# A change to a kernel

A Trainium2 kernel in raw Bass for eight cores. Each change is traced through the code before it is run; then its result is given, and at the end why.

## The inputs

From the reference program:

~~~python
kernel_name = 'mk_recurrent_d1_jaxref_2048_e0c6b1'
~~~

The reference program's inputs, by name, type and shape, before any split over the cores:

~~~text
L0_attn_feat_patch: float32 [8, 2048, 2048]
L0_attn_ln_w: float32 [2048]
L0_attn_ln_b: float32 [2048]
L0_attn_in_proj_W: float32 [96, 2048]
L0_attn_conv_w: float32 [96, 1, 3]
L0_attn_conv_b: float32 [96]
L0_attn_x_proj_W: float32 [38, 96]
L0_attn_dt_proj_W: float32 [96, 6]
L0_attn_dt_proj_b: float32 [96]
L0_attn_A_log: float32 [96, 16]
L0_attn_D_param: float32 [96]
L0_attn_out_proj_W: float32 [2048, 96]
L0_ffn_w1: float32 [5632, 2048]
L0_ffn_w2: float32 [2048, 5632]
L0_ffn_w3: float32 [5632, 2048]
~~~

## The kernel

This version passes the check below. Parts that the changes do not touch are left out, as marked.

~~~python
import numpy as np
from contextlib import ExitStack
import concourse.bass as bass
import concourse.mybir as mybir
from concourse.bass_utils import run_bass_kernel_spmd
F32 = mybir.dt.float32
BF16 = mybir.dt.bfloat16
I16 = mybir.dt.int16
F8 = mybir.dt.float8e4
AF = mybir.ActivationFunctionType
ALU = mybir.AluOpType
AXX = mybir.AxisListType.X
L = 2048
C = 2048
H = 5632
D = 96
NST = 16
RK = 6
EPS = 1e-5
NT = L // 128
NCC = C // 128
HB = 512
NHB = H // HB
NK2 = H // 128
EARLY = 5
WN = float(H * C)
NSTG = 4
# ... lines 28 to 33 stand in the diff
U3 = len(UNITS)
for _hb in range(EARLY, NHB):
    for _t in range(NT):
        UNITS += [("a", _hb, _t), ("b", _hb, _t)]
NU = len(UNITS)
UI = {u: i for i, u in enumerate(UNITS)}
# ... lines 40 to 60 stand in the diff
    _put(D1, ("d", "1", 0, _q))
_m3 = [("m", "3", b, q) for b in range(1, NHB) for q in range(4)]
_m3 += [("d", "3", 0, q) for q in range(4)]
_q1 = [("q", "1", hb, q) for hb in range(1, EARLY) for q in range(4)]
_free = [u for u in range(75) if not (u % 16 in (2, 5, 8, 11) and u < 64)]
_pick = {_free[(i * (len(_free) - 1)) // 43] for i in range(44)}
for _u in range(75):
    if _u % 16 in (2, 5, 8, 11) and _u < 64:
        _put(AFTER[_u], _q1.pop(0))
    elif _u in _pick:
        _put(AFTER[_u], _m3.pop(0))
U_SUM3 = 75
U_FIN3 = 77
U_QD3 = 77
# ... lines 75 to 86 stand in the diff
for _hb in range(EARLY, NHB):
    _q = [("q", m, _hb + 1, q) for m in "13" for q in range(4)] if _hb + 1 < NHB else []
    for _t in range(NT):
        _w = AFTER[UI[("b", _hb, _t)]]
        if _q and _t in (0, 1, 3, 4, 6, 7, 9, 10):
            _put(_w, _q.pop(0))
        if _hb < EARLY + 3:
            _n = 1 if _m2 and _t < 15 else 0
            for _ in range(_n):
                _put(_w, _m2.pop(0))
        elif _hb < NHB - 1:
            _n = 1 if _t >= 1 and len(_q2) > (30 if _hb == NHB - 3 else 15) else 0
            for _ in range(_n):
                _put(_w, _q2.pop(0))
        elif 1 <= _t <= 8:
            for _ in range(2):
                if _q2:
# ... lines 104 to 116 stand in the diff
MPASS["1"] = _n
for _p in D1:
    _n += 1
    PASS_DONE[_p] = _n
    QORD[_p] = len(QORD)
for _u in range(NU):
    for _p in AFTER[_u]:
# ... lines 124 to 131 left out
    if _u == U_QD3:
        for _p in D3:
            _n += 1
            PASS_DONE[_p] = _n
            QORD[_p] = len(QORD)
# ... lines 137 to 145 stand in the diff
SPILL_P = {QPIECE[("2", k, 0)]: k for k in SPILL}
SPILL_SLOT = {s: [p for p in SPILL_P if p % NSTG == s] for s in range(NSTG)}
def qx_home(k):
# ... lines 149 to 156 stand in the diff
EXP_AT = {}
for _s in range(2 * NST):
    _u = U_SC0 + SCD * _s - 2
    if _u >= U3 - 2 and (_s - (U3 - U_SC0) // SCD) % 2 == 1:
        _u -= SCD
    EXP_AT.setdefault(_u, []).append(_s)
def build_core_program():
    nc = bass.Bass("TRN2", target_bir_lowering=False)
    dr = {}
    def din(name, shp, dt=F32, kind="ExternalInput"):
        dr[name] = nc.dram_tensor(name, list(shp), dt, kind=kind).ap()
    din("x", (L, C))
# ... lines 169 to 175 stand in the diff
    din("Alog", (D, NST))
    din("Dp", (D, 1))
    din("convw", (D, 3))
    din("convb", (D, 1))
    din("dtb", (D, 1))
    din("lnw", (128, NCC))
    din("lnb", (128, NCC))
    din("out", (L, C), kind="ExternalOutput")
    din("h_scr", (L, H), kind="Internal")
# ... lines 185 to 189 left out
    SB = lambda n, shp, dt=F32: es.enter_context(nc.sbuf_tensor(n, list(shp), dt))
    SEM = lambda n: es.enter_context(nc.semaphore(n))
    qx = SB("qx", (128, NT * C), BF16)
    wq = SB("wq", (128, 4 * 8192), F8)
    stg = SB("stg", (128, NSTG * 2048))
    i16 = SB("i16", (128, 2 * 2048), I16)
    sh = SB("sh", (128, 6 * HB))
    yb = SB("yb", (D, L))
    at = SB("at", (128, 46 * 256))
    ident = SB("ident", (128, 128))
# ... lines 200 to 215 stand in the diff
    r12c = SB("r12c", (128, NT))
    axc = SB("axc", (128, NT))
    tc1 = SB("tc1", (128, NT))
    szc = SB("szc", (128, NT))
    sxi = SB("sxi", (128, NT))
    sx1 = SB("sx1", (128, NT))
    sx3 = SB("sx3", (128, NT))
    hsq = SB("hsq", (128, NT))
    hsd = SB("hsd", (128, NT))
    hst = SB("hst", (128, 2 * NT))
    th = SB("th", (128, 16))
    convw_c = lambda j: sm[0:D, j:j + 1]
    convb_c = sm[0:D, 3:4]
    dtb_c = sm[0:D, 4:5]
    Dp_c = sm[0:D, 5:6]
    bvec_c = sm[0:D, 6:7]
    one_c = sm[0:D, 7:8]
    eps_c = sm[:, 8:9]
    eps2_c = sm[:, 9:10]
    carry_c = sm[0:D, 10:11]
# ... lines 236 to 240 left out
    def mcol(p):
        kind, m, b, q = PIECES[p]
        i = WS[m] * NK2 + (b if m == "2" else 4 * b + q)
# ... lines 244 to 250 stand in the diff
    qbb = lambda t: sh[:, (t % 3) * 1024:(t % 3 + 1) * 1024].bitcast(BF16)
    dump = i16[:, 0:2048].bitcast(BF16)
    stg_s = lambda p: stg[:, (p % NSTG) * 2048:(p % NSTG + 1) * 2048]
# ... lines 254 to 262 stand in the diff
    dA = lambda s: at[0:D, 16 * KB + (s % 3) * HL:16 * KB + (s % 3 + 1) * HL]
# ... lines 264 to 271 stand in the diff
    HT = [at2[:, 0:NK2 * 128], wq2[:, 8192:8192 + NK2 * 128]]
    outproj_sb = at[0:D, 11 * KB:19 * KB]
    qx8 = qx[:].bitcast(F8)
    def w2c(k):
        if k < N_AT:
            return at8[:, 19 * 1024 + k * 2048:19 * 1024 + (k + 1) * 2048]
        if k < N_AT + N_WQ:
            i = k - N_AT
# ... lines 280 to 282 left out
    xo = lambda t: wqf[:, (t % 2) * 2048:(t % 2 + 1) * 2048]
    gg = lambda v: sh[:, (v % 3) * HB:(v % 3 + 1) * HB]
    rr = lambda v: sh[:, (3 + v % 3) * HB:(4 + v % 3) * HB]
# ... lines 286 to 297 stand in the diff
    s_zt = SEM("s_zt")
    s_zev = SEM("s_zev")
    s_qt = SEM("s_qt")
    s_qev = SEM("s_qev")
    s_ip = SEM("s_ip")
    s_ipe = SEM("s_ipe")
# ... lines 304 to 318 stand in the diff
    s_pje = SEM("s_pje")
    s_bcs = SEM("s_bcs")
    s_sp = SEM("s_sp")
    s_du = SEM("s_du")
# ... lines 323 to 335 left out
    s_g = SEM("s_g")
# ... lines 337 to 339 left out
    NCST = 10
    def bank_wait(eng, i):
# ... lines 342 to 346 left out
        elif UNITS[k][0] == "a":
            eng.wait_ge(s_ea, AORD[UNITS[k]] + 1)
        else:
            eng.wait_ge(s_eb, BORD[UNITS[k]] + 1)
    blk_ctx = nc.Block("main")
# ... lines 352 to 365 stand in the diff
            elif o < NP:
                sy.wait_ge(s_pc, PASS_DONE[o])
            else:
                sy.wait_ge(s_pc, PASS_END + (o - NP) + 1)
        def load_piece(p):
            kind, m, b, q = PIECES[p]
            if p >= NSTG:
                slot_wait(p - NSTG)
            src = dr["w2T"][b] if m == "2" else wsrc[m][b, q]
            sy.dma_start(out=stg_s(p), in_=src).then_inc(s_stg[p % NSTG], 16)
        def load_h(t, j):
            n = 4 * t + j
# ... lines 378 to 385 stand in the diff
        def turn_h(t, j):
            n = 4 * t + j
            sy.wait_ge(s_q2, NQ + n + 1)
            if t >= 2 and j == 0:
                sy.wait_ge(s_mf, 4 * (t - 2) + 4)
            sy.dma_start_transpose(
# ... lines 392 to 394 left out
            ).then_inc(s_ht[n % 2], 16)
        def load_x(t):
            if t >= 2:
# ... lines 398 to 406 stand in the diff
            for p in AFTER[u]:
                load_piece(p)
            kind, hb, t = UNITS[u]
            if u == U3 + 64:
                sy.wait_ge(s_ya, 2 * NST)
                sy.dma_start(out=outproj_sb, in_=dr["outprojT"][:]).then_inc(s_op, 16)
            if kind == "b" and hb == NHB - 1 and t >= 8:
# ... lines 414 to 421 left out
        sy.wait_ge(s_mm, NU)
# ... lines 423 to 431 left out
                    if t + 2 < NT:
                        load_h(t + 2, j)
        for i in range(2):
# ... lines 435 to 443 stand in the diff
        g.drain()
        g.tensor_single_scalar(ident[:], iob, 0.0, ALU.is_equal)
# ... lines 446 to 454 stand in the diff
            g.wait_ge(s_zt, 4 * (t - 4) + 4)
# ... lines 456 to 468 stand in the diff
                g.wait_ge(s_bcs, 16)
                g.wait_ge(s_du, 1)
            if s >= 2:
                g.wait_ge(s_yp, s - 1)
                g.wait_ge(s_ya, s - 1)
            g.dma_start(out=Bn(s), in_=dr["bc_scr"][n:n + 1, half(s)]
                        .to_broadcast([D, HL])).then_inc(s_bl[s % 2], 16)
            g.dma_start(out=Cn(s), in_=dr["bc_scr"][NST + n:NST + n + 1, half(s)]
                        .to_broadcast([D, HL])).then_inc(s_cl[s % 2], 16)
        def add_y(s):
            g.wait_ge(s_yp, s + 1)
            g.tensor_tensor(yb[:, half(s)], yb[:, half(s)], Cn(s), ALU.add
# ... lines 481 to 505 stand in the diff
                g.tensor_tensor(Bn(s), Bn(s), du[:, half(s)], ALU.mult
                                ).then_inc(s_bm, 1)
                if s >= 1:
                    add_y(s - 1)
                if s + 1 < 2 * NST:
                    load_bc(s + 1)
            if u == U_SC0 + SCD * 2 * NST:
                add_y(2 * NST - 1)
            if u >= 1:
                for p in AFTER[u - 1]:
                    if p in SPILL_P:
                        g.wait_ge(s_q2, QORD[p] + 1)
                        g.dma_start(out=dr["w2q_scr"][SPILL_P[p]], in_=stg8(p)
                                    ).then_inc(s_w2s[p % NSTG], 16)
            if kind == "b" and hb == NHB - 1 and t == 0:
                for i in range(NSTG):
                    g.wait_ge(s_w2s[i], 16 * len(SPILL_SLOT[i]))
# ... lines 523 to 528 stand in the diff
                                    ).then_inc(s_w2l, 16)
        for v in range(4 * NT):
            t, cb = v // 4, v % 4
            g.wait_ge(s_ev, v + 1)
            g.dma_start(out=dr["out"][t * 128:(t + 1) * 128, cb * 512:(cb + 1) * 512],
# ... lines 534 to 544 stand in the diff
                    pe.wait_ge(s_fold, 1)
                if g >= 2:
                    pe.wait_ge(s_ipe, g - 1)
            pe.wait_ge(s_zev, 16 * g + 12 + b + 1)
            for c in range(4 * b, 4 * b + 4):
                ins = pe.matmul(ps[6 + g % 2][0:D, :], inproj_sb[:, c * D:(c + 1) * D],
                                zT[:, c, :], start=(c == 0), stop=(c == NCC - 1))
            ins.then_inc(s_ip, 1)
        def turn_q(t):
            pe.wait_ge(s_qb, t + 1)
            for b in range(2):
# ... lines 556 to 558 left out
                for c in range(8):
                    ins = pe.transpose(bk[:, c * 128:(c + 1) * 128],
                                       qbb(t)[:, (8 * b + c) * 128:(8 * b + c + 1) * 128],
                                       identb[:])
                ins.then_inc(s_qt, 1)
        pe.wait_ge(s_gset, 1)
        for t in range(NT):
            pe.wait_ge(s_zn, t + 1)
            for b in range(4):
                if t % 4 == 0 and t > 0:
                    in_proj(t // 4 - 1, b)
                if t >= 1:
                    pe.wait_ge(s_zev, 4 * (t - 1) + b + 1)
                for c in range(4):
                    cc = 4 * b + c
                    ins = pe.transpose(ps[b][:, c * 128:(c + 1) * 128],
                                       xt(t)[:, cc * 128:(cc + 1) * 128], ident[:])
# ... lines 576 to 581 stand in the diff
        def mean_total(i, m):
            pe.wait_ge(s_msum, i)
            pe.matmul(ps[6][:, 0:1], onesm[:], wcol(m), start=True, stop=True
# ... lines 585 to 588 left out
        pe.wait_ge(s_zev, 4 * NT)
        for u in range(NU):
            kind, hb, t = UNITS[u]
            m = "1" if kind == "a" else "3"
            bank_wait(pe, u)
            for c in range(NCC):
                if t == 0 and c % 4 == 0:
                    pe.wait_ge(s_q2, QORD[QPIECE[(m, hb, c // 4)]] + 1)
                ins = pe.matmul(bank(u)[:], qx[:, t * C + c * 128:t * C + (c + 1) * 128],
                                wq_s((m, hb))[:, c * HB:(c + 1) * HB],
                                start=(c == 0), stop=(c == NCC - 1))
            ins.then_inc(s_mm, 1)
            if U_PJ <= u < U_PJ + 4:
                j = u - U_PJ
                cols = slice(j * 512, (j + 1) * 512)
                if j == 0:
# ... lines 605 to 626 stand in the diff
        for v in range(4 * NT):
            t, cb = v // 4, v % 4
            cols = slice(cb * 512, (cb + 1) * 512)
# ... lines 630 to 633 left out
            pe.matmul(ps[6 + v % 2][:], yb[:, t * 128:(t + 1) * 128], outproj_sb[:, cols],
# ... lines 635 to 639 left out
            if v == 0:
                pe.wait_ge(s_q2, NQ)
                pe.wait_ge(s_w2l, 16 * N_SP)
            for k in range(NK2):
                ins = pe.matmul(bank(NU + v)[:], HT[t % 2][:, k * 128:(k + 1) * 128],
                                w2c(k)[:, cols], start=(k == 0), stop=(k == NK2 - 1))
# ... lines 646 to 666 stand in the diff
            v.drain()
            v.tensor_scalar(axc[:, c1], axc[:, c1], tc1[:, c1], EPS, ALU.mult, ALU.max)
            v.drain()
            v.reciprocal(szc[:, c1], axc[:, c1])
            v.tensor_single_scalar(sxi[:, c1], axc[:, c1], 1.0 / 127.0, ALU.mult)
            v.drain()
            v.tensor_scalar(szc[:, c1], szc[:, c1], tc1[:, c1], 127.0, ALU.mult, ALU.mult)
            v.drain()
            if t >= 3:
                v.wait_ge(s_qt, 2 * (t - 3) + 2)
# ... lines 677 to 708 stand in the diff
            if m == "2":
                v.tensor_single_scalar(w2h_c, winv(m), 1.0 / 127.0, ALU.mult)
            else:
                v.tensor_single_scalar((sx1 if m == "1" else sx3)[:], sxi[:], winv(m),
                                       ALU.mult)
            v.reciprocal(wscale(m), winv(m))
            v.drain()
            v.tensor_copy(th[:, 10:11], wscale(m)).then_inc(s_thr, 1)
        def dual_sum(p):
            v.wait_ge(s_stg[p % NSTG], 16 * (p // NSTG + 1))
            v.tensor_reduce(mcol(p), stg_s(p), AXX, ALU.add, apply_absolute_value=True)
        def clip_piece(p):
            kind, m, b, q = PIECES[p]
            n = QORD[p]
            v.wait_ge(s_pc, PASS_DONE[p])
            if m == "2":
                dst = stg8(p) if p in SPILL_P else w2c(b)
                if b == 0:
                    v.wait_ge(s_ya, 2 * NST)
                if b in QX_DIR:
                    v.wait_ge(s_mm, UI[("b", NHB - 1, qx_home(b)[0])] + 1)
            else:
                dst = wq_s((m, b))[:, q * 2048:(q + 1) * 2048]
                i = WIDX[(m, b)]
# ... lines 733 to 739 stand in the diff
            c1 = slice(t, t + 1)
            mx = hst[:, t:t + 1]
            v.drain()
            v.tensor_reduce(mx, hmx[:, t * NHB:(t + 1) * NHB], AXX, ALU.max)
            v.drain()
            v.tensor_scalar(mx, mx, sx3[:, c1], EPS, ALU.mult, ALU.max)
            v.drain()
            v.reciprocal(hst[:, NT + t:NT + t + 1], mx)
            v.tensor_single_scalar(hsd[:, c1], mx, w2h_c, ALU.mult)
            v.drain()
            v.tensor_scalar(hsq[:, c1], hst[:, NT + t:NT + t + 1], sx3[:, c1], 127.0,
                            ALU.mult, ALU.mult).then_inc(s_hc, 1)
        def h_cast(n):
# ... lines 753 to 778 stand in the diff
                        h_cast(t - 10)
            if u >= 1:
                for p in AFTER[u - 1]:
                    if PIECES[p][0] == "q":
                        clip_piece(p)
                    elif PIECES[p][0] == "d":
                        dual_sum(p)
            if u == U_QD3 + 1:
# ... lines 787 to 811 stand in the diff
                v.tensor_single_scalar(spt[:, j * 512:(j + 1) * 512], ps[6 + j % 2][0:D, :],
                                       dtb_c, ALU.add).then_inc(s_pje, 1)
            if u == U_DU:
# ... lines 815 to 823 stand in the diff
                v.wait_ge(s_ex, s + 1)
                v.drain()
                v.tensor_tensor_scan(Bn(s), dA(s), Bn(s), 0.0 if s % 2 == 0 else carry_c,
                                     ALU.mult, ALU.add).then_inc(s_sc, 1)
                v.drain()
                if s % 2 == 0:
                    v.tensor_copy(carry_c, Bn(s)[:, HL - 1:HL])
                v.wait_ge(s_cl[s % 2], 16 * (s // 2 + 1))
                v.tensor_tensor(Cn(s), Bn(s), Cn(s), ALU.mult).then_inc(s_yp, 1)
        for n in (6, 7):
            h_cast(n)
        for w in range(4 * NT):
            t, cb = w // 4, w % 4
            c1 = slice(t, t + 1)
            cols = slice(cb * 512, (cb + 1) * 512)
# ... lines 839 to 847 stand in the diff
            v.drain()
            v.wait_ge(s_g, w + 1)
            v.tensor_tensor(rr(w), rr(w), gg(w), ALU.mult)
            v.drain()
            v.tensor_tensor(xo(t)[:, cols], rr(w), xo(t)[:, cols], ALU.add).then_inc(s_ev, 1)
            if 1 <= t < NT - 1 and cb in (0, 1):
                for j in (2 * cb, 2 * cb + 1):
                    h_cast(4 * (t + 1) + j)
    @blk.scalar
# ... lines 857 to 874 stand in the diff
                sc.activation(qx[:, t * C + b * 1024:t * C + (b + 1) * 1024],
                              ps[4 + b][:].bitcast(BF16), AF.Copy).then_inc(s_qev, 1)
        def sum_piece(p):
            sc.wait_ge(s_stg[p % NSTG], 16 * (p // NSTG + 1))
            sc.activation(stg_s(p), stg_s(p), AF.Abs, accum_out=mcol(p)).then_inc(s_pc, 1)
        def scale_piece(p):
            n = QORD[p]
            sc.wait_ge(s_stg[p % NSTG], 16 * (p // NSTG + 1))
# ... lines 883 to 886 left out
        def h_piece(n):
            t = n // 4
            p = NP + n
            sc.wait_ge(s_stg[p % NSTG], 16 * (p // NSTG + 1))
# ... lines 891 to 893 left out
                sc.wait_ge(s_ht[n % 2], 16 * ((n - 2) // 2 + 1))
            else:
# ... lines 896 to 909 stand in the diff
        for p in D1:
            scale_piece(p)
        for u in range(NU):
            kind, hb, t = UNITS[u]
            if u == U2B:
                sc.preload_act_table_set("exp_and_others")
            if u == U3:
                sc.preload_act_table_set("silu_and_others")
# ... lines 918 to 929 stand in the diff
                for s in EXP_AT[u]:
                    if s == 0:
                        sc.wait_ge(s_du, 1)
                    if s >= 3:
                        sc.wait_ge(s_sc, s - 2)
                    sc.activation(dA(s), delta[:, half(s)], AF.Exp,
                                  scale=A_sb[:, s // 2:s // 2 + 1]).then_inc(s_ex, 1)
                if u >= U3:
                    sc.preload_act_table_set("silu_and_others")
            for p in AFTER[u]:
                if PIECES[p][0] == "m":
                    sum_piece(p)
                elif PIECES[p][0] == "q":
# ... lines 943 to 958 stand in the diff
                sc.activation(spt, spt, AF.Abs)
                sc.activation(A_sb[:], A_sb[:], AF.Copy, scale=-1.0)
                sc.drain()
                sc.activation(spt, spt, AF.Exp, scale=-1.0)
                sc.drain()
                sc.activation(spt, spt, AF.Ln, bias=one_c).then_inc(s_sp, 1)
                sc.preload_act_table_set("silu_and_others")
            if kind == "b" and hb == NHB - 1 and t >= 9:
                h_piece(t - 9)
        h_piece(7)
        for w in range(4 * NT):
            t, cb = w // 4, w % 4
            sc.wait_ge(s_mf, w + 1)
            if w == 0:
                sc.wait_ge(s_eb, NT * NHB)
            if w >= 3:
                sc.wait_ge(s_ev, w - 2)
            sc.activation(gg(w), bank(NU + w)[:], AF.Silu, scale=hsd[:, t:t + 1]
                          ).then_inc(s_g, 1)
            if 1 <= t < NT - 1 and cb in (0, 1):
# ... lines 979 to 988 left out
def kernel(L0_attn_feat_patch, L0_attn_ln_w, L0_attn_ln_b, L0_attn_in_proj_W,
# ... lines 990 to 992 left out
    f32 = lambda a: np.ascontiguousarray(np.asarray(a), dtype=np.float32)
    x = f32(L0_attn_feat_patch)
    def blocks(w):
        w = f32(w).reshape(NHB, HB, 4, 4, 128).transpose(0, 2, 4, 3, 1)
        return np.ascontiguousarray(w).reshape(NHB, 4, 128, 4 * HB)
    shared = {
# ... lines 999 to 1007 stand in the diff
        "convw": f32(L0_attn_conv_w).reshape(D, 3),
        "convb": f32(L0_attn_conv_b).reshape(D, 1),
        "dtb": f32(L0_attn_dt_proj_b).reshape(D, 1),
        "lnw": np.ascontiguousarray(f32(L0_attn_ln_w).reshape(NCC, 128).T),
        "lnb": np.ascontiguousarray(f32(L0_attn_ln_b).reshape(NCC, 128).T),
# ... lines 1013 to 1022 left out
~~~

## The check

Each version is built for the chip and then run in the instruction-level simulator with its race detector on. The run must end, and the outputs must be finite and agree with the reference within bounds. A version can fail by a data race, a semaphore race, a deadlock, NaN or inf, wrong values, a read of memory that it has not written, or a refusal by the build. The simulator fills memory that was never written with NaN and refuses most reads of bytes that still belong to an earlier tile. The race detector takes semaphore waits and drains, with what follows from them, as order. Queue order serves between TensorE's matmuls and transposes, except in the row-tile case below; on another engine it does not order a compute instruction's write after an earlier compute instruction's read, whatever the distance. It also counts as data races, when nothing orders them, two engines on one PSUM bank and 32-partition quadrant, reads included; two matmuls from different row tiles of one tiling mode into one bank and quadrant; and two Pool instructions in which different Q7 cores both read or both write the same 16 partitions, the cores being counted from each operand's start partition. A wait on an engine's compute instruction covers its earlier compute instructions. Most reads of SBUF or PSUM bytes last written under another tensor's name are refused, padding included.

## Change 1, to the kernel above

~~~diff
--- before.py
+++ after.py
@@ -28,6 +28,7 @@
 HP = H // 4
 HL = L // 2
 NB = 6
+NG = 7
 UNITS = [("a", hb, t) for hb in range(EARLY) for t in range(NT)]
 U2B = len(UNITS)
 UNITS += [("b", hb, t) for hb in range(EARLY) for t in range(NT)]
@@ -40,21 +41,27 @@
 AORD = {u: i for i, u in enumerate([x for x in UNITS if x[0] == "a"])}
 BORD = {u: i for i, u in enumerate([x for x in UNITS if x[0] == "b"])}
 NEARLY = EARLY * NT
+def gslot_a(j):
+    return j if j < NEARLY else NEARLY + j
+def gslot_b(k):
+    return NEARLY + k
+def nload(g):
+    return len(range(NEARLY + (g - NEARLY) % NG, g + 1, NG))
 WBLK = [("1", hb) for hb in range(EARLY)] + [("3", hb) for hb in range(EARLY)]
 for _hb in range(EARLY, NHB):
     WBLK += [("1", _hb), ("3", _hb)]
 WIDX = {b: i for i, b in enumerate(WBLK)}
 def end_unit(b):
     return UI[("a" if b[0] == "1" else "b", b[1], NT - 1)]
-PRO = [[] for _ in range(NT)]
+PRO = [[] for _ in range(NT + 1)]
 AFTER = [[] for _ in range(NU)]
 PIECES = []
 def _put(where, piece):
     PIECES.append(piece)
     where.append(len(PIECES) - 1)
 _m1 = [("m", "1", b, q) for b in range(1, NHB) for q in range(4)]
-for _t in range(NT):
-    for _ in range(((_t + 1) * 40) // NT - (_t * 40) // NT):
+for _t in range(NT + 1):
+    for _ in range(((_t + 1) * 36) // NT - (_t * 36) // NT if _t < NT else 4):
         _put(PRO[_t], _m1.pop(0))
 D1 = []
 for _q in range(4):
@@ -75,12 +82,8 @@
 D3 = [p for p in range(len(PIECES)) if PIECES[p][:2] == ("d", "3")]
 _q3 = [("q", "3", hb, q) for hb in range(1, EARLY) for q in range(4)]
 _q3 += [("q", m, EARLY, q) for m in "13" for q in range(4)]
-for _u in range(U2B, U3):
-    _t, _hb = _u % 16, (_u - U2B) // 16
-    if _hb < EARLY - 1 and _t in (1, 5, 9, 12):
-        _put(AFTER[_u], _q3.pop(0))
-    elif _hb == EARLY - 1 and _t in (1, 3, 5, 7, 9, 11, 13, 14):
-        _put(AFTER[_u], _q3.pop(0))
+for _i in range(24):
+    _put(AFTER[U2B + 1 + 3 * _i], _q3.pop(0))
 assert not _q1 and not _q3 and not _m3
 _m2 = [("m", "2", k, 0) for k in range(NK2)]
 _q2 = [("q", "2", k, 0) for k in range(NK2)]
@@ -104,13 +107,14 @@
                     _put(_w, _q2.pop(0))
     assert not _q
 assert not _m2 and not _q2
-U_FIN2 = UI[("b", EARLY + 2, NT - 1)]
+U_SUM2 = UI[("b", EARLY + 2, NT - 1)]
+U_TOT2 = U_SUM2 + 2
 NP = len(PIECES)
 PASS_DONE = {}
 QORD = {}
 MPASS = {}
 _n = 0
-for _t in range(NT):
+for _t in range(NT + 1):
     for _p in PRO[_t]:
         _n += 1
         PASS_DONE[_p] = _n
@@ -137,9 +141,9 @@
 PASS_END = _n
 NQ = len(QORD)
 QPIECE = {PIECES[p][1:]: p for p in QORD}
-N_AT = 13
+N_AT = 12
 N_WQ = 2
-N_SP = 16
+N_SP = 17
 QX_DIR = list(range(N_AT + N_SP, NK2))
 QX_SPL = list(range(N_AT + N_WQ, N_AT + N_SP))
 SPILL = list(range(N_AT, N_AT + N_SP))
@@ -149,8 +153,8 @@
     if k in QX_DIR:
         i = k - QX_DIR[0]
         return i // 2, i % 2
-    i = k - QX_SPL[0]
-    return 8 + i // 2, i % 2
+    i = len(QX_DIR) + k - QX_SPL[0]
+    return i // 2, i % 2
 U_CV, U_SU, U_PJ, U_DT, U_SPL, U_DU, U_BC0 = 8, 12, 16, 22, 28, 30, 34
 U_SC0, SCD = 84, 4
 SCAN_AT = {U_SC0 + SCD * s: s for s in range(2 * NST)}
@@ -169,7 +173,7 @@
     din("w1B", (NHB, 4, 128, 4 * HB))
     din("w3B", (NHB, 4, 128, 4 * HB))
     din("w2T", (NK2, 128, C))
-    din("inprojT", (C, D))
+    din("inprojT", (128, NCC * D))
     din("outprojT", (D, C))
     din("xprojT", (D, RK + 2 * NST))
     din("dtT", (RK, D))
@@ -200,16 +204,15 @@
     identb = SB("identb", (128, 128), BF16)
     onesm = SB("onesm", (128, 128))
     xprojT_sb = SB("xprojT_sb", (D, RK + 2 * NST))
-    dtT_sb = SB("dtT_sb", (RK, D))
+    dtT_sb = SB("dtT_sb", (2 * NST + RK, D))
     A_sb = SB("A_sb", (D, NST))
     sm = SB("sm", (128, 16))
     lnw_sb = SB("lnw_sb", (128, NCC))
     lnb_sb = SB("lnb_sb", (128, NCC))
     mtmp = SB("mtmp", (128, 3 * NK2))
     hmx = SB("hmx", (128, NT * NHB))
-    nmc = SB("nmc", (128, NT))
-    ssum = SB("ssum", (128, NT))
-    ssq = SB("ssq", (128, NT))
+    mv = SB("mv", (128, 2 * NT))
+    bst = SB("bst", (128, 2 * 24))
     std1 = SB("std1", (128, NT))
     std12 = SB("std12", (128, NT))
     r1c = SB("r1c", (128, NT))
@@ -244,7 +247,7 @@
         return mtmp[:, i:i + 1]
     xt = lambda t: at[:, (t % 4) * 2048:(t % 4 + 1) * 2048]
     inproj_sb = at[:, 8192:8192 + NCC * D]
-    xin = at[0:D, 38 * 256:46 * 256]
+    xin = yb
     wqf = wq[:].bitcast(F32)
     zT = wqf.rearrange("p (a b) -> p a b", b=512)
     qb = lambda t: sh[:, (t % 3) * 1024:(t % 3 + 1) * 1024].bitcast(I16)
@@ -254,9 +257,9 @@
     stg8 = lambda p: stg_s(p)[:, 0:512].bitcast(F8)
     i16_s = lambda n: i16[:, (n % 2) * 2048:(n % 2 + 1) * 2048]
     wq_s = lambda b: wq[:, (WIDX[b] % 4) * 8192:(WIDX[b] % 4 + 1) * 8192]
-    ga = lambda j: sh[:, (j % 3) * HB:(j % 3 + 1) * HB]
-    hs = lambda k: sh[:, (3 + k % 3) * HB:(4 + k % 3) * HB]
     KB = 256
+    gs = lambda g: (sh[:, (g % NG) * HB:(g % NG + 1) * HB] if g % NG < 6
+                    else at[:, 44 * KB:46 * KB])
     delta = at[0:D, 0:8 * KB]
     du = at[0:D, 8 * KB:16 * KB]
     spt = at[0:D, 16 * KB:24 * KB]
@@ -264,8 +267,8 @@
     Bn = lambda s: at[0:D, 28 * KB + (s % 2) * HL:28 * KB + (s % 2 + 1) * HL]
     Cn = lambda s: at[0:D, 36 * KB + (s % 2) * HL:36 * KB + (s % 2 + 1) * HL]
     half = lambda s: slice((s % 2) * HL, (s % 2 + 1) * HL)
-    bc_sb = at[0:2 * NST, 24 * KB:32 * KB]
-    dr_sb = at[0:RK, 32 * KB:40 * KB]
+    bcd_sb = at[0:2 * NST + RK, 8 * KB:16 * KB]
+    ucv = at[0:D, 32 * KB:40 * KB]
     at8 = at[:].bitcast(F8)
     at2 = at[:].bitcast(BF16)
     wq2 = wq[:].bitcast(BF16)
@@ -286,12 +289,14 @@
     ps = [es.enter_context(nc.psum_tensor(f"ps{i}", [128, 512], F32)) for i in range(8)]
     bank = lambda i: ps[i % NB]
     s_cst = SEM("s_cst")
+    s_xf = [SEM(f"s_xf{i}") for i in range(4)]
     s_x = [SEM(f"s_x{i}") for i in range(4)]
     s_stg = [SEM(f"s_stg{i}") for i in range(NSTG)]
     s_gset = SEM("s_gset")
     s_bv = SEM("s_bv")
     s_fold = SEM("s_fold")
     s_st = SEM("s_st")
+    s_sq = SEM("s_sq")
     s_zn = SEM("s_zn")
     s_qi = SEM("s_qi")
     s_qb = SEM("s_qb")
@@ -304,15 +309,16 @@
     s_pc = SEM("s_pc")
     s_msum = SEM("s_msum")
     s_mtot = SEM("s_mtot")
+    s_ds = SEM("s_ds")
     s_thr = SEM("s_thr")
     s_q2 = SEM("s_q2")
     s_w2s = [SEM(f"s_w2s{i}") for i in range(NSTG)]
     s_mm = SEM("s_mm")
     s_ea = SEM("s_ea")
     s_eb = SEM("s_eb")
-    s_as = [SEM(f"s_as{i}") for i in range(3)]
-    s_al = [SEM(f"s_al{i}") for i in range(3)]
-    s_hs = [SEM(f"s_hs{i}") for i in range(3)]
+    s_hm = SEM("s_hm")
+    s_gs = [SEM(f"s_gs{i}") for i in range(NG)]
+    s_al = [SEM(f"s_al{i}") for i in range(NG)]
     s_cv = SEM("s_cv")
     s_u = SEM("s_u")
     s_pj = SEM("s_pj")
@@ -352,14 +358,11 @@
     blk = blk_ctx.__enter__()
     @blk.sync
     def _(sy):
-        for src, dst in (("Alog", A_sb[:]), ("Dp", Dp_c), ("convw", sm[0:D, 0:3]),
-                         ("convb", convb_c), ("dtb", dtb_c), ("lnw", lnw_sb[:]),
-                         ("lnb", lnb_sb[:]), ("xprojT", xprojT_sb[:]),
-                         ("dtT", dtT_sb[:])):
-            sy.dma_start(out=dst, in_=dr[src][:]).then_inc(s_cst, 16)
-        sy.dma_start(out=inproj_sb.rearrange("p (a d) -> p a d", a=NCC),
-                     in_=dr["inprojT"].rearrange("(a p) d -> p a d", p=128)
-                     ).then_inc(s_cst, 16)
+        def first_x(t):
+            sy.dma_start(out=xt(t), in_=dr["x"][t * 128:(t + 1) * 128, :]
+                         ).then_inc(s_xf[t], 16)
+        first_x(0)
+        first_x(1)
         def slot_wait(o):
             if o in SPILL_P:
                 sy.wait_ge(s_w2s[o % NSTG], 16 * (SPILL_SLOT[o % NSTG].index(o) + 1))
@@ -378,8 +381,8 @@
             p = NP + n
             slot_wait(p - NSTG)
             if j == 0:
-                k = BORD[("b", NHB - 1, t)]
-                sy.wait_ge(s_hs[k % 3], 16 * (k // 3 + 1))
+                g = gslot_b(BORD[("b", NHB - 1, t)])
+                sy.wait_ge(s_gs[g % NG], 16 * (g // NG + 1))
             sy.dma_start(out=stg_s(p)[:, 0:HP],
                          in_=dr["h_scr"][t * 128:(t + 1) * 128, j * HP:(j + 1) * HP]
                          ).then_inc(s_stg[p % NSTG], 16)
@@ -398,9 +401,19 @@
                 sy.wait_ge(s_o[t % 2], 64 * (t // 2))
             sy.dma_start(out=xo(t), in_=dr["x"][t * 128:(t + 1) * 128, :]
                          ).then_inc(s_xo[t % 2], 16)
-        for t in range(NT):
+        for t in range(NT + 1):
             for p in PRO[t]:
                 load_piece(p)
+            if t < 2:
+                first_x(2 + t)
+            if t == 0:
+                sy.dma_start(out=inproj_sb, in_=dr["inprojT"][:]).then_inc(s_cst, 16)
+                for src, dst in (("lnw", lnw_sb[:]), ("lnb", lnb_sb[:]),
+                                 ("Alog", A_sb[:]), ("Dp", Dp_c),
+                                 ("convw", sm[0:D, 0:3]), ("convb", convb_c),
+                                 ("dtb", dtb_c), ("xprojT", xprojT_sb[:]),
+                                 ("dtT", dtT_sb[2 * NST:2 * NST + RK, :])):
+                    sy.dma_start(out=dst, in_=dr[src][:]).then_inc(s_cst, 16)
         for p in D1:
             load_piece(p)
         for u in range(NU):
@@ -435,9 +448,9 @@
             sy.wait_ge(s_o[i], 64 * (NT // 2))
     @blk.gpsimd
     def _(g):
-        for t in range(4):
-            g.dma_start(out=xt(t), in_=dr["x"][t * 128:(t + 1) * 128, :]
-                        ).then_inc(s_x[t % 4], 16)
+        g.memset(sm[:, 8:9], EPS)
+        g.memset(sm[:, 9:10], EPS * EPS)
+        g.memset(sm[0:D, 7:8], 1.0)
         iob = sh[:, 0:128]
         g.iota(iob, [[1, 128]], channel_multiplier=-1,
                allow_small_or_imprecise_dtypes=True)
@@ -446,9 +459,6 @@
         g.drain()
         g.tensor_copy(identb[:], ident[:])
         g.memset(onesm[:], 1.0)
-        g.memset(sm[:, 8:9], EPS)
-        g.memset(sm[:, 9:10], EPS * EPS)
-        g.memset(sm[0:D, 7:8], 1.0)
         g.drain()
         g.tensor_copy(th[:, 15:16], sm[:, 8:9]).then_inc(s_gset, 1)
         for t in range(4, NT):
@@ -456,13 +466,6 @@
             g.wait_ge(s_qi, t - 4 + 1)
             g.dma_start(out=xt(t), in_=dr["x"][t * 128:(t + 1) * 128, :]
                         ).then_inc(s_x[t % 4], 16)
-        def load_gate(k):
-            if k < 3:
-                g.wait_ge(s_as[k], 16 * len(range(k, NEARLY, 3)))
-            else:
-                g.wait_ge(s_eb, k - 2)
-            g.dma_start(out=ga(k), in_=dr["a_scr"][k // NT, k % NT]
-                        ).then_inc(s_al[k % 3], 16)
         def load_bc(s):
             n = s // 2
             if s == 0:
@@ -481,25 +484,12 @@
                             ).then_inc(s_ya, 1)
         for u in range(NU):
             kind, hb, t = UNITS[u]
-            if kind == "a" and u < U2B:
-                g.wait_ge(s_ea, u + 1)
-                g.dma_start(out=dr["a_scr"][hb, t], in_=ga(u)
-                            ).then_inc(s_as[u % 3], 16)
             if u == U_DT:
-                g.wait_ge(s_pje, 8)
-                g.dma_start(out=dr["bc_scr"][:], in_=bc_sb).then_inc(s_bcs, 16)
+                g.wait_ge(s_pje, 4)
+                g.dma_start(out=dr["bc_scr"][:], in_=bcd_sb[0:2 * NST, :]
+                            ).then_inc(s_bcs, 16)
             if u == U_BC0:
                 load_bc(0)
-            if u == U2B - 1:
-                for k in range(3):
-                    load_gate(k)
-            if kind == "b":
-                k = BORD[UNITS[u]]
-                g.wait_ge(s_eb, k + 1)
-                g.dma_start(out=dr["h_scr"][t * 128:(t + 1) * 128, hb * HB:(hb + 1) * HB],
-                            in_=hs(k)).then_inc(s_hs[k % 3], 16)
-                if k + 3 < NEARLY:
-                    load_gate(k + 3)
             if u in SCAN_AT:
                 s = SCAN_AT[u]
                 g.wait_ge(s_bl[s % 2], 16 * (s // 2 + 1))
@@ -523,6 +513,7 @@
                 for k in range(N_AT, N_AT + N_WQ):
                     g.dma_start(out=w2c(k), in_=dr["w2q_scr"][k]).then_inc(s_w2l, 16)
             if kind == "b" and hb == NHB - 1:
+                g.wait_ge(s_mm, u + 1)
                 for k in QX_SPL:
                     if qx_home(k)[0] == t:
                         g.dma_start(out=w2c(k), in_=dr["w2q_scr"][k]
@@ -534,11 +525,6 @@
                         in_=xo(t)[:, cb * 512:(cb + 1) * 512]).then_inc(s_o[t % 2], 16)
     @blk.tensor
     def _(pe):
-        pe.wait_ge(s_cst, 16 * NCST)
-        for c in range(NCC):
-            ins = pe.matmul(ps[6][0:D, 0:1], inproj_sb[:, c * D:(c + 1) * D],
-                            lnb_sb[:, c:c + 1], start=(c == 0), stop=(c == NCC - 1))
-        ins.then_inc(s_bv, 1)
         def in_proj(g, b):
             if b == 0:
                 if g == 0:
@@ -576,6 +562,13 @@
                 ins.then_inc(s_zt, 1)
             if t >= 1:
                 turn_q(t - 1)
+            if t == 1:
+                pe.wait_ge(s_cst, 16 * NCST)
+                for c in range(NCC):
+                    ins = pe.matmul(ps[6][0:D, 0:1], inproj_sb[:, c * D:(c + 1) * D],
+                                    lnb_sb[:, c:c + 1], start=(c == 0),
+                                    stop=(c == NCC - 1))
+                ins.then_inc(s_bv, 1)
         turn_q(NT - 1)
         for b in range(4):
             in_proj(NT // 4 - 1, b)
@@ -605,22 +598,20 @@
                     pe.wait_ge(s_u, 1)
                     pe.wait_ge(s_thr, 1)
                     pe.wait_ge(s_ipe, 4)
-                else:
-                    pe.wait_ge(s_pje, 2 * j)
-                pe.matmul(ps[6][0:2 * NST, :], xprojT_sb[:, RK:RK + 2 * NST],
-                          yb[:, cols], start=True, stop=True)
-                pe.matmul(ps[7][0:RK, :], xprojT_sb[:, 0:RK], yb[:, cols],
+                if j >= 2:
+                    pe.wait_ge(s_pje, j - 1)
+                pe.matmul(ps[6 + j % 2][0:2 * NST + RK, :], xprojT_sb[:], ucv[:, cols],
                           start=True, stop=True).then_inc(s_pj, 1)
             if U_DT <= u < U_DT + 4:
                 j = u - U_DT
-                pe.wait_ge(s_pje, 8 + max(0, j - 1))
-                pe.matmul(ps[6 + j % 2][0:D, :], dtT_sb[:],
-                          dr_sb[:, j * 512:(j + 1) * 512],
+                pe.wait_ge(s_pje, 4 + max(0, j - 1))
+                pe.matmul(ps[6 + j % 2][0:D, :], dtT_sb[2 * NST:2 * NST + RK, :],
+                          bcd_sb[2 * NST:2 * NST + RK, j * 512:(j + 1) * 512],
                           start=True, stop=True).then_inc(s_pj, 1)
             if u == U_FIN3:
-                pe.wait_ge(s_pje, 12)
+                pe.wait_ge(s_pje, 8)
                 mean_total(2, "3")
-            if u == U_FIN2:
+            if u == U_TOT2:
                 mean_total(3, "2")
         pe.wait_ge(s_op, 16)
         pe.wait_ge(s_ya, 2 * NST)
@@ -646,21 +637,24 @@
             ins.then_inc(s_mf, 1)
     @blk.vector
     def _(v):
-        v.wait_ge(s_cst, 16 * NCST)
-        v.wait_ge(s_gset, 1)
-        v.wait_ge(s_bv, 1)
-        v.tensor_copy(bvec_c, ps[6][0:D, 0:1])
-        ip3 = inproj_sb.rearrange("p (a d) -> p a d", a=NCC)
-        v.tensor_tensor(ip3, ip3, lnw_sb[:].unsqueeze(2).to_broadcast([128, NCC, D]),
-                        ALU.mult).then_inc(s_fold, 1)
+        def x_stats(t):
+            b6 = bst[:, (t % 2) * 24:(t % 2 + 1) * 24]
+            if t < 4:
+                v.wait_ge(s_xf[t], 16)
+            else:
+                v.wait_ge(s_x[t % 4], 16 * (t // 4))
+            for i in range(4):
+                v.bn_stats(b6[:, 6 * i:6 * i + 6], xt(t)[:, i * 512:(i + 1) * 512])
+            v.drain()
+            v.bn_aggr(mv[:, 2 * t:2 * t + 2], b6).then_inc(s_st, 1)
         def x_head(t):
             c1 = slice(t, t + 1)
-            v.wait_ge(s_st, t + 1)
+            v.wait_ge(s_sq, t + 1)
             v.reciprocal(r1c[:, c1], std1[:, c1])
             v.reciprocal(r12c[:, c1], std12[:, c1])
             v.drain()
-            v.tensor_scalar(xt(t), xt(t), nmc[:, c1], r12c[:, c1], ALU.add, ALU.mult
-                            ).then_inc(s_zn, 1)
+            v.tensor_scalar(xt(t), xt(t), mv[:, 2 * t:2 * t + 1], r12c[:, c1],
+                            ALU.subtract, ALU.mult).then_inc(s_zn, 1)
             v.tensor_tensor(tc1[:, c1], std12[:, c1], r1c[:, c1], ALU.mult)
             v.drain()
             v.tensor_reduce(axc[:, c1], xt(t), AXX, ALU.max, apply_absolute_value=True)
@@ -677,32 +671,33 @@
             v.tensor_single_scalar(qb(t), xt(t), szc[:, c1], ALU.mult).then_inc(s_qi, 1)
             v.drain()
             v.tensor_copy(qbb(t), qb(t)).then_inc(s_qb, 1)
-        def z_out(t):
-            g, o = t // 4, (t % 4) * 128
-            for b in range(4):
-                v.wait_ge(s_zt, 4 * t + b + 1)
-                if t % 4 == 0 and g >= 1:
-                    v.wait_ge(s_ip, 4 * (g - 1) + b + 1)
-                v.tensor_copy(zT[:, 4 * b:4 * b + 4, o:o + 128],
-                              ps[b][:].rearrange("p (a b) -> p a b", b=128)
-                              ).then_inc(s_zev, 1)
         def ip_out(g):
             v.wait_ge(s_ip, 4 * g + 4)
             v.tensor_single_scalar(xin[:, g * 512:(g + 1) * 512], ps[6 + g % 2][0:D, :],
                                    bvec_c, ALU.add).then_inc(s_ipe, 1)
+        v.wait_ge(s_gset, 1)
+        x_stats(0)
         for t in range(NT):
+            if t + 1 < NT:
+                x_stats(t + 1)
             x_head(t)
-            if t >= 1:
-                z_out(t - 1)
+            if t == 2:
+                v.wait_ge(s_bv, 1)
+                v.tensor_copy(bvec_c, ps[6][0:D, 0:1])
+                ip3 = inproj_sb.rearrange("p (a d) -> p a d", a=NCC)
+                v.tensor_tensor(ip3, ip3,
+                                lnw_sb[:].unsqueeze(2).to_broadcast([128, NCC, D]),
+                                ALU.mult).then_inc(s_fold, 1)
             if t % 4 == 2 and t > 4:
                 ip_out(t // 4 - 1)
-        z_out(NT - 1)
-        ip_out(NT // 4 - 1)
-        def mean_sum(i, m):
+        def mean_sum(m):
             v.drain()
             v.wait_ge(s_pc, MPASS[m])
+            if m == "1":
+                v.wait_ge(s_ds, 2)
             v.tensor_reduce(wcol(m), mtmp[:, WS[m] * NK2:(WS[m] + 1) * NK2], AXX, ALU.add
                             ).then_inc(s_msum, 1)
+        def mean_scale(i, m):
             v.wait_ge(s_mtot, i)
             v.tensor_scalar(winv(m), ps[6][:, 0:1], 1.0 / WN, EPS, ALU.mult, ALU.max)
             v.drain()
@@ -733,7 +728,7 @@
                 if i >= 4:
                     v.wait_ge(s_mm, end_unit(WBLK[i - 4]) + 1)
                 else:
-                    v.wait_ge(s_ip, NT)
+                    v.wait_ge(s_ip, 12 + WIDX[(m, b)] + 1)
             v.tensor_scalar(dst, i16_s(n), -1.0, 1.0, ALU.max, ALU.min, saturate=False
                             ).then_inc(s_q2, 1)
         def h_scale(t):
@@ -753,26 +748,27 @@
             v.wait_ge(s_pc, PASS_END + n + 1)
             pc = i16_s(NQ + n)[:, 0:HP]
             v.tensor_copy(pc.bitcast(BF16), pc).then_inc(s_q2, 1)
-        for p in D1:
+        for p in D1[:2]:
             dual_sum(p)
-        mean_sum(1, "1")
+        mean_sum("1")
+        mean_scale(1, "1")
         for p in D1:
             clip_piece(p)
+        ip_out(NT // 4 - 1)
         for u in range(NU):
             kind, hb, t = UNITS[u]
             if kind == "b":
                 k = BORD[UNITS[u]]
                 v.wait_ge(s_mm, u + 1)
+                g = gslot_b(k)
                 if k < NEARLY:
-                    v.wait_ge(s_al[k % 3], 16 * (k // 3 + 1))
+                    v.wait_ge(s_al[g % NG], 16 * nload(g))
                 else:
                     v.wait_ge(s_ea, k + 1)
-                if k >= 3:
-                    v.wait_ge(s_hs[k % 3], 16 * ((k - 3) // 3 + 1))
-                v.tensor_tensor(hs(k), bank(u)[:], ga(k), ALU.mult).then_inc(s_eb, 1)
+                v.tensor_tensor(gs(g), bank(u)[:], gs(g), ALU.mult).then_inc(s_eb, 1)
                 v.drain()
-                v.tensor_reduce(hmx[:, t * NHB + hb:t * NHB + hb + 1], hs(k), AXX, ALU.max,
-                                apply_absolute_value=True)
+                v.tensor_reduce(hmx[:, t * NHB + hb:t * NHB + hb + 1], gs(g), AXX, ALU.max,
+                                apply_absolute_value=True).then_inc(s_hm, 1)
                 if hb == NHB - 1:
                     h_scale(t)
                     if t >= 10:
@@ -787,25 +783,28 @@
                 for p in D3:
                     clip_piece(p)
             if u == U_SUM3:
-                mean_sum(2, "3")
-            if u == U_FIN2:
-                mean_sum(3, "2")
+                mean_sum("3")
+                mean_scale(2, "3")
+            if u == U_SUM2:
+                mean_sum("2")
+            if u == U_TOT2 + 1:
+                mean_scale(3, "2")
             if u == U_CV:
                 v.drain()
-                v.tensor_scalar(yb[:], xin, convw_c(1), convb_c, ALU.mult, ALU.add)
+                v.tensor_scalar(ucv, xin[:], convw_c(1), convb_c, ALU.mult, ALU.add)
                 v.drain()
-                v.scalar_tensor_tensor(yb[:, 1:L], xin[:, 0:L - 1], convw_c(0), yb[:, 1:L],
-                                       ALU.mult, ALU.add)
+                v.scalar_tensor_tensor(ucv[:, 1:L], xin[:, 0:L - 1], convw_c(0),
+                                       ucv[:, 1:L], ALU.mult, ALU.add)
                 v.drain()
-                v.scalar_tensor_tensor(yb[:, 0:L - 1], xin[:, 1:L], convw_c(2),
-                                       yb[:, 0:L - 1], ALU.mult, ALU.add
+                v.scalar_tensor_tensor(ucv[:, 0:L - 1], xin[:, 1:L], convw_c(2),
+                                       ucv[:, 0:L - 1], ALU.mult, ALU.add
                                        ).then_inc(s_cv, 1)
             if U_PJ <= u < U_PJ + 4:
                 j = u - U_PJ
                 cols = slice(j * 512, (j + 1) * 512)
                 v.wait_ge(s_pj, j + 1)
-                v.tensor_copy(bc_sb[:, cols], ps[6][0:2 * NST, :]).then_inc(s_pje, 1)
-                v.tensor_copy(dr_sb[:, cols], ps[7][0:RK, :]).then_inc(s_pje, 1)
+                v.tensor_copy(bcd_sb[:, cols], ps[6 + j % 2][0:2 * NST + RK, :]
+                              ).then_inc(s_pje, 1)
             if U_DT <= u < U_DT + 4:
                 j = u - U_DT
                 v.wait_ge(s_pj, 4 + j + 1)
@@ -815,9 +814,11 @@
                 v.wait_ge(s_sp, 1)
                 v.scalar_tensor_tensor(delta, spt, 0.001, delta, ALU.mult, ALU.add)
                 v.drain()
-                v.tensor_tensor(du, delta, yb[:], ALU.mult)
+                v.wait_ge(s_bcs, 16)
+                v.tensor_tensor(du, delta, ucv, ALU.mult)
+                v.tensor_single_scalar(yb[:], ucv, Dp_c, ALU.mult)
                 v.drain()
-                v.tensor_single_scalar(yb[:], yb[:], Dp_c, ALU.mult).then_inc(s_du, 1)
+                v.tensor_copy(carry_c, Dp_c).then_inc(s_du, 1)
             if u - 1 in SCAN_AT:
                 s = SCAN_AT[u - 1]
                 v.wait_ge(s_bm, s + 1)
@@ -839,9 +840,10 @@
             if cb == 0:
                 v.wait_ge(s_xo[t % 2], 16 * (t // 2 + 1))
             if w == 0:
-                for i in range(3):
-                    v.wait_ge(s_hs[i], 16 * len(range(i, NT * NHB, 3)))
-            v.tensor_scalar(rr(w), xo(t)[:, cols], nmc[:, c1], r1c[:, c1], ALU.add, ALU.mult)
+                for i in range(NG):
+                    v.wait_ge(s_gs[i], 16 * len(range(i, NEARLY + NT * NHB, NG)))
+            v.tensor_scalar(rr(w), xo(t)[:, cols], mv[:, 2 * t:2 * t + 1], r1c[:, c1],
+                            ALU.subtract, ALU.mult)
             v.wait_ge(s_po, w + 1)
             v.drain()
             v.tensor_tensor(rr(w), ps[6 + w % 2][:], rr(w), ALU.add)
@@ -857,18 +859,22 @@
     def _(sc):
         sc.preload_act_table_set("sqrt_and_others")
         sc.wait_ge(s_gset, 1)
-        def x_stats(t):
+        def x_roots(t):
             c1 = slice(t, t + 1)
-            sc.wait_ge(s_x[t % 4], 16 * (t // 4 + 1))
-            sc.activation(dump, xt(t), AF.Copy, accum_out=ssum[:, c1])
-            sc.drain()
-            sc.activation(nmc[:, c1], ssum[:, c1], AF.Copy, scale=-1.0 / C)
-            sc.drain()
-            sc.activation(dump, xt(t), AF.Square, bias=nmc[:, c1], accum_out=ssq[:, c1])
-            sc.drain()
-            sc.activation(std1[:, c1], ssq[:, c1], AF.Sqrt, scale=1.0 / C, bias=eps_c)
-            sc.activation(std12[:, c1], ssq[:, c1], AF.Sqrt, scale=(1.0 + EPS) / C,
-                          bias=eps2_c).then_inc(s_st, 1)
+            va = mv[:, 2 * t + 1:2 * t + 2]
+            sc.wait_ge(s_st, t + 1)
+            sc.activation(std1[:, c1], va, AF.Sqrt, bias=eps_c)
+            sc.activation(std12[:, c1], va, AF.Sqrt, scale=1.0 + EPS, bias=eps2_c
+                          ).then_inc(s_sq, 1)
+        def z_out(t):
+            g, o = t // 4, (t % 4) * 128
+            for b in range(4):
+                sc.wait_ge(s_zt, 4 * t + b + 1)
+                if t % 4 == 0 and g >= 1:
+                    sc.wait_ge(s_ip, 4 * (g - 1) + b + 1)
+                sc.activation(zT[:, 4 * b:4 * b + 4, o:o + 128],
+                              ps[b][:].rearrange("p (a b) -> p a b", b=128), AF.Copy
+                              ).then_inc(s_zev, 1)
         def q_out(t):
             for b in range(2):
                 sc.wait_ge(s_qt, 2 * t + b + 1)
@@ -896,14 +902,24 @@
                 sc.wait_ge(s_q2, NQ - 1 + n)
             sc.activation(i16_s(NQ + n)[:, 0:HP], stg_s(p)[:, 0:HP], AF.Copy,
                           scale=hsq[:, t:t + 1]).then_inc(s_pc, 1)
+        x_roots(0)
         for t in range(NT):
-            x_stats(t)
+            if t + 1 < NT:
+                x_roots(t + 1)
+            if t >= 1:
+                z_out(t - 1)
             for p in PRO[t]:
                 sum_piece(p)
-            if t >= 2:
-                q_out(t - 2)
-        q_out(NT - 2)
+            if t >= 1:
+                q_out(t - 1)
+        z_out(NT - 1)
+        for p in PRO[NT]:
+            sum_piece(p)
         q_out(NT - 1)
+        for p in D1[2:]:
+            sc.wait_ge(s_stg[p % NSTG], 16 * (p // NSTG + 1))
+            sc.drain()
+            sc.activation(dump, stg_s(p), AF.Abs, accum_out=mcol(p)).then_inc(s_ds, 1)
         sc.preload_act_table_set("silu_and_others")
         sc.wait_ge(s_thr, 1)
         sc.drain()
@@ -918,12 +934,23 @@
             if kind == "a":
                 j = AORD[UNITS[u]]
                 sc.wait_ge(s_mm, u + 1)
-                if j >= NEARLY:
-                    sc.wait_ge(s_eb, j - 2)
-                elif j >= 3:
-                    sc.wait_ge(s_as[j % 3], 16 * (j // 3))
-                sc.activation(ga(j), bank(u)[:], AF.Silu, scale=sx1[:, t:t + 1]
+                g = gslot_a(j)
+                if g >= NG:
+                    sc.wait_ge(s_gs[g % NG], 16 * (g // NG))
+                sc.activation(gs(g), bank(u)[:], AF.Silu, scale=sx1[:, t:t + 1]
                               ).then_inc(s_ea, 1)
+            if U2B - 4 <= u < U3 - 4:
+                k = u - (U2B - 4)
+                g = gslot_b(k)
+                sc.wait_ge(s_gs[g % NG], 16 * (g // NG))
+                sc.dma_start(out=gs(g), in_=dr["a_scr"][k // NT, k % NT]
+                             ).then_inc(s_al[g % NG], 16)
+            if kind == "b":
+                k = BORD[UNITS[u]]
+                g = gslot_b(k)
+                sc.wait_ge(s_hm, k + 1)
+                sc.dma_start(out=dr["h_scr"][t * 128:(t + 1) * 128, hb * HB:(hb + 1) * HB],
+                             in_=gs(g)).then_inc(s_gs[g % NG], 16)
             if u in EXP_AT:
                 if u >= U3:
                     sc.preload_act_table_set("exp_and_others")
@@ -943,16 +970,20 @@
                     if PIECES[p][1] == "2":
                         sc.wait_ge(s_thr, 3)
                     scale_piece(p)
+            if u < U2B:
+                sc.wait_ge(s_ea, u + 1)
+                sc.dma_start(out=dr["a_scr"][hb, t], in_=gs(u)
+                             ).then_inc(s_gs[u % NG], 16)
             if u == U_QD3:
                 sc.wait_ge(s_thr, 2)
                 for p in D3:
                     scale_piece(p)
             if u == U_SU:
                 sc.wait_ge(s_cv, 1)
-                sc.activation(yb[:], yb[:], AF.Silu).then_inc(s_u, 1)
+                sc.activation(ucv, ucv, AF.Silu).then_inc(s_u, 1)
             if u == U_SPL:
                 sc.preload_act_table_set("natural_log_exp_and_others")
-                sc.wait_ge(s_pje, 12)
+                sc.wait_ge(s_pje, 8)
                 sc.activation(A_sb[:], A_sb[:], AF.Exp)
                 sc.activation(delta, spt, AF.Relu, scale=0.001)
                 sc.drain()
@@ -999,9 +1030,10 @@
         "w1B": blocks(L0_ffn_w1),
         "w3B": blocks(L0_ffn_w3),
         "w2T": np.ascontiguousarray(f32(L0_ffn_w2).T).reshape(NK2, 128, C),
-        "inprojT": np.ascontiguousarray(f32(L0_attn_in_proj_W).T),
+        "inprojT": np.ascontiguousarray(f32(L0_attn_in_proj_W).reshape(D, NCC, 128)
+                                        .transpose(2, 1, 0)).reshape(128, NCC * D),
         "outprojT": np.ascontiguousarray(f32(L0_attn_out_proj_W).T),
-        "xprojT": np.ascontiguousarray(f32(L0_attn_x_proj_W).T),
+        "xprojT": np.ascontiguousarray(np.roll(f32(L0_attn_x_proj_W), -RK, axis=0).T),
         "dtT": np.ascontiguousarray(f32(L0_attn_dt_proj_W).T),
         "Alog": f32(L0_attn_A_log),
         "Dp": f32(L0_attn_D_param).reshape(D, 1),
~~~

### Trace

1. The diff in order.
- NG=7, with gslot_a, gslot_b and nload.
- PRO gets a 17th list; q3 pieces move to AFTER[81+3i]; U_SUM2 and U_TOT2 replace U_FIN2.
- N_AT goes 13→12, N_SP 16→17, and qx_home changes.
- inprojT layout changes; dtT_sb sits on partitions 32:38; nmc/ssum/ssq become mv/bst.
- xin becomes yb. The ga/hs rings become gs: six slots in sh plus at[44KB:46KB]. bcd_sb is at 8..16KB, ucv at 32..40KB.
- New semaphores are s_xf, s_sq, s_ds, s_hm, s_gs[7], s_al[7].
- sync loads the first x tiles and the constants. gpsimd loses the a_scr, gate and h_scr DMAs.
- PE computes bv at t==1, one x-projection matmul per j, and dt from row 32.
- vector does bn_stats; scalar does roots, z_out, two D1 sums and the a_scr, gate and h_scr DMAs that gpsimd loses.
- The final vector loop waits on s_gs.

2. Prologue counts. PRO holds 36+4=40 pieces, as before. NCST=10 is met by inproj plus nine small DMAs. `s_x[t % 4], 16 * (t // 4)` gives 16 at t=4, the first gpsimd reload, since tiles 0..3 use s_xf. Consistent.

3. Can the prologue lock up? Scalar t=1 waits s_st 3, from x_stats(3-1) at vector t=1, after x_head(0), which needs s_sq 1 (already given). z_out(0) then feeds PE t=1. The bv matmuls follow turn_q(0), and vector waits s_bv only after x_head(2). x_stats(4) at vector t=3 needs zt 4 and qi 1, both earlier. No cycle there.

4. Statistics. bn_stats takes 512 columns four times; `v.drain()` precedes bn_aggr. x_head reads mv only after s_sq, which scalar raises after s_st. Mean subtraction and sqrt(var+eps) match the old formulas. bst halves are reused two tiles later, with drains between.

5. D1. The vector sums two pieces and scalar two, into mtmp; `v.wait_ge(s_ds, 2)` joins them. dump aliases i16_s(0), but `sc.drain()` stands before scale_piece. Clips wait s_ip 12+i+1, and wq slot i holds exactly zT blocks 4i..4i+3, read by in_proj(3, i). Closed.

6. Projection. The roll by -6 puts B and C in rows 0..31 and dt in rows 32..37. lhsT and rhs of the dt matmul both start at partition 32, a legal row tile. Bank 6 is rewritten by dt j=0 after s_pje 4, and j=2 after s_pje 5. ucv overlaps inproj_sb (32..38KB), but ip_out(3) waits s_ip 16 before U_CV. du overwrites bcd_sb after s_bcs 16, and after the dt reads through s_pj. Bn(1) and Cn(0) overlay ucv, but load_bc(0) waits s_du, which follows the last ucv read.

7. q3 pieces. hb=4 of "3" has WIDX 9 and needs WBLK[5], ending at unit 95; its pieces are at 117..126, used at 144. ("1",5) needs unit 111, pieces 129..138. ("3",5) needs unit 127, pieces 141..150. All in time.

8. Spills. w2c in `at` ends at 19+24=43KB, below slot 6 at 44KB. QX_DIR has 15 pieces at homes 0..7, and QX_SPL 15 at (7,1)..(14,1). s_w2l gets 2+15=17. Is the wq load of k=12,13 at (b,10,0), ahead of the new s_mm wait, safe? Piece 28 is clipped by vector after it evacuated (b,9,15); gpsimd waits that clip's s_q2 and then s_w2s. This orders the load after ("3",9), the last user of slot 3. The exact w2c addresses in wq are left out.

9. The gs ring in the A phase. g=7 waits s_gs[0]≥16, the store of g=0. g=79 waits s_gs[2]≥16*11, the store of g=72. Loads: u=76 gives g=80, waiting for the store of 73, issued at u=73. u=83 gives g=87, waiting for the store of 80, issued at u=80. nload(80)=1 and nload(87)=2. The a_scr data of k was already waited for when slot k+7 was taken. Sound.

10. Late phase. Unit j=80 has g=160 and waits for 153. Each b unit: vector multiplies in place, reduces and raises s_hm; then scalar issues `sc.dma_start(out=dr["h_scr"]..., in_=gs(g)).then_inc(s_gs[g % NG], 16)`. The last a unit has g=255 and waits for the store of 248. Scalar therefore never waits for the stores 249..255 inside this loop.

11. Who touches those slots next? `gg = lambda v: sh[:, (v % 3) * HB:...]` uses slots 0, 1, 2, and rr uses 3, 4, 5. Formerly slots 0..2 were ga, never read by an h_scr store. Now g=252 (t=12) is slot 0, g=253 slot 1, g=254 slot 2, all sources of h_scr DMAs. Vector covers rr with `v.wait_ge(s_gs[i], ...)` over all seven at w == 0. Scalar, before writing gg(0), has only `sc.wait_ge(s_mf, w + 1)` and `sc.wait_ge(s_eb, NT * NHB)`; s_ev comes from w≥3.

12. Does s_mf≥1 imply those stores finished? PE's v=0 work needs HT[0], thus turn_h(0, j), thus h rows of t=0. load_h(0), load_h(1) and load_h(2) wait for stores 240, 241 and 242 only. The printed waits s_q2≥NQ, s_w2l, s_op and s_ya do not involve stores 252..254. s_eb=176 says only that the multiplies are done. h_piece(7) waits on staging for t=1. Vector's full s_gs wait comes after h_cast(7) and reaches scalar first through s_ev at w=3. Some PE and sync lines are left out, but no printed line ties an s_gs wait for t=12..14 to s_mf 1.

13. Could scalar's own queue order close it? It issued the DMA, but issuing it does not show that it has completed; the Trainium skill, on DMA ordering, goes by the semaphore reaching the full count. So the Silu writing gg(0) in sh[0:512] is unordered with the DMA reading gs(252). The same holds for gg(1) with 253 and gg(2) with 254.

14. Weighing. The prologue, projection, spill and mid-kernel ring checks close. The remaining fault is a write after an unfinished DMA read in sh slots 0..2. It may leave values intact in time, since several transposes pass in between, but a detector based on waits should report it. The forecast is a data race at the start of the final loop.

Verdict before the run: it fails with a data race (chance of passing: 10 in 100).

### Result

The version failed with a data race.

~~~text
RaceCondition: Single-core race (core 0)
WRITE(sh) without proper synchronization with prior op READ(sh) that updates s_gs0 to 592, but this WRITE only waited on s_gs0 >= 576. The prior op is SDMA packets on HWDGE queue of Activation (qActDynamicHW) engines 0,1,2,3,4,5,6,7,8,9,10,11,12,13,14,15 (#332 on engine 0).
Prior Instruction I-16370 : ACT DMACopy out=[dt.float32@h_scr_set+8655872:[[5632, 128], [1, 512]]] in=[dt.float32@sh_set:[[3072, 128], [1, 512]]] queue=qActDynamicHW mode=Copy oob_is_err=True cce_op=AluOpType.bypass single_packet=False ant_dge_precooked=True  update:S[s_gs0]+=16
Current Instruction I-16404 : ACT Activation out=[dt.float32@sh_set:[[3072, 128], [1, 512]]] in=[dt.float32@ps4_set:[[512, 128], [1, 512]], 0, dt.float32@hsd_set:[[16, 128], [1, 1]], 0] func=ActivationFunctionType.Silu  update:S[s_g]++1
~~~

## Trying a fix

Steps 11 to 13 found this. The WRITE(sh) is the Silu into gg(0); the READ is store g=252, h_scr offset 8655872 (t=12, hb=10), which raises s_gs0 to 592 against a wait of 576. Scalar needs every slot's final store count before w=0, covering 253 and 254 too.

~~~diff
--- before.py
+++ after.py
@@ -1003,4 +1003,6 @@
             if w == 0:
                 sc.wait_ge(s_eb, NT * NHB)
+                for i in range(NG):
+                    sc.wait_ge(s_gs[i], 16 * len(range(i, NEARLY + NT * NHB, NG)))
             if w >= 3:
                 sc.wait_ge(s_ev, w - 2)
~~~

The 256 ring entries give 37 stores on slots 0 to 3 and 36 on slots 4 to 6, so s_gs0 is awaited at 592 and gg(0), gg(1) and gg(2) follow all reads of their slots. Scalar issues these stores before this loop, and each has already waited for s_ea or s_hm, so the waits can be met. The remaining risk is a second race that this one hid in the final loop or in left-out lines; a pass is the likelier result. Chance of passing: 84 in 100.

The patched version passed the check.

The run confirms that the reported race is gone and that no second one was hidden; the patched version was not run on a chip. The patch cures the fault. The cause's "Scalar needs every slot's final store count" asks too much: `gg` uses `v % 3`, so only slots 0 to 2 matter. The waits on slots 3 to 6 hold the first `Silu` for stores whose bytes no `gg` touches, so the patch orders more than the fault needs. No other printed place needs mending.

## Why change 1 failed

The deciding rule comes from the message, and the Trainium skill's DMA page agrees: only the full semaphore count shows completion, not the issuing queue. In the passing kernel `ga` slots 0..2 were never sources of `h_scr` stores, so `s_eb` was enough there. A chip has no guarantee either. Whether the bytes would ever be spoiled is unclear, since a long group of matmuls stands between (not run).

The trace in hindsight. The forecast was right, and steps 10, 11 and 13 decided it.

Two claims rest on left-out PE lines: step 12's, that vector's full `s_gs` wait "reaches scalar first through s_ev at w=3", and step 13's "gg(2) with 254". Bank 6 is reused at v = 2, and a PE wait on vector's w = 0 read would likely order `gg(2)` after vector's full `s_gs` wait. The message names only the write of `gg(0)`. Step 8 also left the `w2c` addresses in `wq` open; the check of the patched version found no race there.

To carry over. When a change merges buffer rings so that a slot becomes the source of a DMA store, check each later phase that reuses those bytes under another name. Every engine writing them needs to be ordered after the slot's last store, here at its full count, not just after the compute that filled it.
